# A change to a kernel

A Trainium2 kernel in Tile for eight cores. Each change is traced through the code before it is run; then its result is given, and at the end why.

## The inputs

From the reference program:

~~~python
kernel_name = 'mk_prb_d2_jaxref_r8_2960ca'
~~~

The reference program's inputs, by name, type and shape, before any split over the cores:

~~~text
L0_attn_hidden_states: bfloat16 [8, 256, 512]
L0_attn_qkv_w: bfloat16 [12288, 512]
L0_attn_out_w: bfloat16 [512, 4096]
L0_attn_gate_w: bfloat16 [4096, 512]
L0_attn_norm_w: bfloat16 [4096]
L0_ffn_router_w: bfloat16 [512, 16]
L0_ffn_router_b: bfloat16 [16]
L0_ffn_router_bias: bfloat16 [16]
L0_ffn_ew1: bfloat16 [16, 512, 128]
L0_ffn_eb1: bfloat16 [16, 128]
L0_ffn_ew2: bfloat16 [16, 512, 128]
L0_ffn_eb2: bfloat16 [16, 128]
L0_ffn_ew3: bfloat16 [16, 128, 512]
L0_ffn_eb3: bfloat16 [16, 512]
L0_ffn_sw1: bfloat16 [512, 256]
L0_ffn_sb1: bfloat16 [256]
L0_ffn_sw2: bfloat16 [512, 256]
L0_ffn_sb2: bfloat16 [256]
L0_ffn_sw3: bfloat16 [256, 512]
L0_ffn_sb3: bfloat16 [512]
L1_attn_Wqkv: bfloat16 [512, 384]
L1_attn_bqkv: bfloat16 [384]
L1_attn_Wo: bfloat16 [128, 512]
L1_attn_bo: bfloat16 [512]
L1_ffn_A: bfloat16 [64, 16, 512]
L1_ffn_B: bfloat16 [64, 512, 16]
L1_ffn_Wr: bfloat16 [64, 512]
~~~

## The kernel

This version passes the check below. Parts that the changes do not touch are left out, as marked.

~~~python
import numpy as np
import ml_dtypes
import concourse.bass as bass
from concourse import mybir
from concourse.masks import make_identity
from concourse.libnrt import PhysicalAddress, get_dma_mask_from_physical, logical_to_physical_core_id
BF = mybir.dt.bfloat16
F32 = mybir.dt.float32
AF = mybir.ActivationFunctionType
ALU = mybir.AluOpType
AX = mybir.AxisListType
RG = [list(range(8))]
ALL = ("core_a", "core_b", "hbm")
NE = 16
def input_shard_spec():
    return {
        "L0_attn_hidden_states": (ALL, None, None),
        "L0_attn_qkv_w": (ALL, None),
        "L0_attn_out_w": (None, ALL),
        "L0_attn_gate_w": (ALL, None),
        "L0_attn_norm_w": (ALL,),
    }
def _decay_table():
    heads, block_layers = 32, 32
    base = 1.0 / 2.0 ** (8.0 / heads)
    factor = 1.0 - 1 / (block_layers - 1 + 1e-05) + 1e-05
    slope = base ** (np.arange(heads, dtype=np.float64) + 1.0) * factor
    j = np.arange(128)[:, None]
    i = np.arange(128)[None, :]
    d0 = np.where(i >= j, np.exp(-slope[:, None, None] * np.maximum(i - j, 0)), 0.0)
    d1 = np.exp(-slope[:, None, None] * (128 + i - j))
    t = np.stack([d0, d1], axis=1)
    t = t.reshape(8, 4, 2, 128, 128).transpose(0, 3, 1, 2, 4)
    return np.ascontiguousarray(t).astype(ml_dtypes.bfloat16)
def _slot_table():
    t = np.zeros((16, 33), np.float32)
    t[:, 0:16] = np.arange(16)[:, None] < np.arange(16)[None, :]
    t[:, 16:32] = np.arange(16)[None, :]
    t[:, 32] = np.arange(16)
    return t.astype(ml_dtypes.bfloat16)
def kernel(tc, ins, outs):
    nc = tc.nc
    V, S, G, T, SY = nc.vector, nc.scalar, nc.gpsimd, nc.tensor, nc.sync
    x = ins["L0_attn_hidden_states"]
    out = outs[0]
    stab_d = nc.inline_tensor(_slot_table(), name="slot_tab")
    decay = nc.inline_tensor(_decay_table(), name="decay_tab")
    from contextlib import ExitStack
    with ExitStack() as es:
        P = lambda name, bufs=1: es.enter_context(tc.sbuf_pool(name=name, bufs=bufs))
        cst = P("cst")
        sb = P("sb")
        wk = P("wk", 2)
        wexp = P("wexp", 3)
        ps = es.enter_context(tc.psum_pool(name="ps", bufs=3))
        def pj():
            return ps.tile([128, 512], F32, name="pj", tag="pj", bufs=3)
        def pjT():
            return ps.tile([128, 1024], BF, name="pjT", tag="pj", bufs=3)
        xo = sb.tile([128, 2, 512], BF, name="xo")
        wnat = sb.tile([128, 12, 512], BF, name="wnat", tag="u16")
# ... lines 62 to 70 stand in the diff
        ones1 = cst.tile([128, 1], BF, name="ones1")
        V.memset(ones1[:], 1.0)
        onesb = cst.tile([16, 16], BF, name="onesb")
        V.memset(onesb[:], 1.0)
        mhalf = cst.tile([128, 1], F32, name="mhalf")
        V.memset(mhalf[:], -0.5)
        er = [sb.tile([128, 8 * 514], BF, name=f"er{t}") for t in range(2)]
        kv1 = sb.tile([128, 4, 4, 512], BF, name="kv1")
        rcv0 = sb.tile([128, 8, 514], BF, name="rcv0")
        every = [er[t][:, 0:4096].rearrange("p (r k i) -> p r k i", r=8, k=4) for t in range(2)]
        rcv = [rcv0[:], er[0][:].rearrange("p (r f) -> p r f", r=8)]
        allo = [kv1[:, 2 * t:2 * t + 2].rearrange("p a b d -> p (a b) d") for t in range(2)]
        cc = es.enter_context(tc.collective(replica_groups=RG, shared_outs=[er[0][:], er[1][:], rcv0[:], kv1[:]], sems=7))
        def layernorm(src, dst):
            st = wk.tile([128, 6], F32, name="lnst", tag="lnst")
            V.bn_stats(st[:], src)
            mv, rs = ln_tail(st[:])
            V.tensor_scalar(dst, src, mv[:, 0:1], rs[:], op0=ALU.subtract, op1=ALU.mult)
        def ln_tail(st):
            mv = wk.tile([128, 2], F32, name="lnmv", tag="lnmv")
            rs = wk.tile([128, 1], F32, name="lnrs", tag="lnrs")
            V.bn_aggr(mv[:], st)
            V.tensor_scalar(mv[:, 1:2], mv[:, 1:2], 1e-5, None, op0=ALU.add)
            G.tensor_tensor(rs[:], mv[:, 1:2], mhalf[:], op=ALU.pow)
            return mv, rs
# ... lines 96 to 102 stand in the diff
                T.transpose(pt[:, k * 128:(k + 1) * 128], xn[t][:, k::4], ident[:])
            V.tensor_copy(xnT[:, t].rearrange("p k i -> p (k i)"), pt[:, 0:512])
# ... lines 105 to 112 stand in the diff
        mask = sb.tile([128, 4, 2, 128], BF, name="mask")
        pid = nc.sync.partition_id()
        V.tensor_copy(mask[0:1, 0, 0, 0:1], xnT[0:1, 0, 0, 0:1])
        SY.dma_start(out=mask[:], in_=decay[bass.ds(pid, 1)].rearrange("o j h k i -> (o j) h k i"))
# ... lines 117 to 122 stand in the diff
        SY.dma_start(out=rbb[:, 0, :], in_=ins["L0_ffn_router_b"].rearrange("(o e) -> o e", o=1).broadcast_to([128, 16]))
        SY.dma_start(out=rbb[:, 1, :], in_=ins["L0_ffn_router_bias"].rearrange("(o e) -> o e", o=1).broadcast_to([128, 16]))
        rows = sb.tile([16, 128], BF, name="rows")
        V.memset(rows[:], 0.0)
        SY.dma_start(out=rows[0:4, :], in_=ins["L0_attn_norm_w"].rearrange("(a b) -> a b", b=128))
        SY.dma_start(out=rows[4:6, :], in_=ins["L0_ffn_sb1"].rearrange("(a b) -> a b", b=128))
        SY.dma_start(out=rows[6:8, :], in_=ins["L0_ffn_sb2"].rearrange("(a b) -> a b", b=128))
        SY.dma_start(out=rows[8:11, :], in_=ins["L1_attn_bqkv"].rearrange("(a b) -> a b", b=128))
        stab = sb.tile([16, 33], BF, name="stab")
        SY.dma_start(out=stab[:], in_=stab_d[:, :])
        eb12 = sb.tile([16, 2, 128], BF, name="eb12")
        SY.dma_start(out=eb12[:, 0, :], in_=ins["L0_ffn_eb1"][:, :])
        SY.dma_start(out=eb12[:, 1, :], in_=ins["L0_ffn_eb2"][:, :])
        sw12 = sb.tile([128, 2, 4, 256], BF, name="sw12", tag="sw12")
        SY.dma_start(out=sw12[:, 0], in_=ins["L0_ffn_sw1"].rearrange("(p k) e -> p k e", k=4))
        SY.dma_start(out=sw12[:, 1], in_=ins["L0_ffn_sw2"].rearrange("(p k) e -> p k e", k=4))
        sw3 = sb.tile([128, 2, 512], BF, name="sw3")
        SY.dma_start(out=sw3[:], in_=ins["L0_ffn_sw3"].rearrange("(c p) e -> p c e", p=128))
        eb3 = sb.tile([16, 512], BF, name="eb3")
        SY.dma_start(out=eb3[:], in_=ins["L0_ffn_eb3"][:, :])
# ... lines 143 to 156 stand in the diff
            if eng[0]:
                S.copy(o, i)
# ... lines 159 to 171 stand in the diff
                    for k in range(4):
# ... lines 173 to 178 stand in the diff
                for c in range(2):
                    for k in range(4):
                        T.transpose(pt[:, (c * 4 + k) * 128:(c * 4 + k + 1) * 128], gnat[:, hh * 2 + c, k::4], ident[:])
                evac(wg[:, 2 * hh:2 * hh + 2].rearrange("p a k o -> p (a k o)"), pt[:])
                yield
            pt = pjT()
# ... lines 185 to 190 stand in the diff
                    T.transpose(pt[:, m * 128:(m + 1) * 128], onat[:, m, h * 128:(h + 1) * 128], ident[:])
                V.tensor_scalar(wo[:, h, :], pt[:, 0:512], nws[:, h:h + 1], None, op0=ALU.mult)
                yield
        kT = [[sb.tile([128, 4, 512], BF, name=f"kT{c}")[:] for c in range(2)], [kv1[:, c] for c in range(2)]]
        vt = [[sb.tile([128, 4, 512], BF, name=f"vt{c}")[:] for c in range(2)], [kv1[:, 2 + c] for c in range(2)]]
        snd = [None, None]
        def proj_steps(p, c, st):
            rhs = [every[p][:, 4 * c:4 * c + 4, k, :] for k in range(4)]
# ... lines 199 to 228 stand in the diff
                for jc in range(p + 1):
                    psc = ps.tile([128, 512], F32, name="sc", tag="sc", bufs=2)
                    for b in range(4):
                        T.matmul(psc[:, b * 128:(b + 1) * 128], lhsT=kT[jc][c][:, h, b * 128:(b + 1) * 128],
                                 rhs=qT[:, h, b * 128:(b + 1) * 128], start=True, stop=True)
                    sm_t = wk.tile([128, 4, 128], BF, name="smt", tag=f"smt{jc}", bufs=2)
                    mk = mask[:, h, p - jc, :].rearrange("p (o i) -> p o i", o=1).broadcast_to([128, 4, 128])
# ... lines 236 to 241 stand in the diff
                        T.matmul(pat[:, b * 128:(b + 1) * 128], lhsT=vt[jc][c][:, b, h * 128:(h + 1) * 128],
                                 rhs=sms[jc][:, b, :], start=(jc == 0), stop=(jc == p))
                V.scalar_tensor_tensor(gd_t[:, h, :], gs[:, h, :], 1.0, pat[:], op0=ALU.add, op1=ALU.mult)
                sq = wk.tile([128, 512], BF, name="sq", tag="sq")
                S.activation(sq[:], pat[:], AF.Square)
                yield
                for b in range(4):
                    T.matmul(pss[:, b * 4 + h:b * 4 + h + 1], lhsT=sq[:, b * 128:(b + 1) * 128], rhs=ones1[:],
                             start=True, stop=True)
            sst = wk.tile([128, 4, 1], F32, name="sst", tag="sst")
            V.tensor_reduce(sst[:].rearrange("p b o -> p (b o)"), pss[:, 0:16].rearrange("p (b h) -> p b h", h=4),
                            axis=AX.X, op=ALU.add)
            hi = snd[p][:, 4 * c:4 * c + 4, 512:513]
# ... lines 255 to 264 stand in the diff
            cc.wait_inc(cc.sems[2 + p], inc, acquire=[rcv0[:] if p == 0 else er[0][:]])
        def weave(*gens):
            live = list(gens)
            while live:
                for g in list(live):
                    for _ in range(g[1]):
                        try:
                            next(g[0])
                        except StopIteration:
                            live.remove(g)
                            break
        def chain(*gens):
            for g in gens:
                yield from g
        gT = sb.tile([16, 2, 128], BF, name="gT")
        selb = sb.tile([16, 16], BF, name="selb")
        idi = sb.tile([1, 17], mybir.dt.int32, name="idi")
        bsl = sb.tile([128, 32], F32, name="bsl")
        def router_steps():
            for t in range(2):
                pr = pj()
                for k in range(4):
                    T.matmul(pr[:, 0:16], lhsT=xnT[:, t, k, :], rhs=rwt[:, k, :], start=(k == 0), stop=(k == 3))
                yield
                lg = wk.tile([128, 16], F32, name="lg", tag="lg")
                V.tensor_tensor(lg[:], pr[:, 0:16], rbb[:, 0, :], op=ALU.add)
                mx = wk.tile([128, 1], F32, name="mx", tag="mx")
                V.tensor_reduce(mx[:], lg[:], axis=AX.X, op=ALU.max, negate=True)
                ex = wk.tile([128, 16], F32, name="ex", tag="ex")
                sm = wk.tile([128, 1], F32, name="sm", tag="sm")
                S.activation(ex[:], lg[:], AF.Exp, bias=mx[:], accum_out=sm[:])
                rsm = wk.tile([128, 1], F32, name="rsm", tag="rsm")
                V.reciprocal(rsm[:], sm[:])
                sc = wk.tile([128, 16], F32, name="scr", tag="scr")
                V.scalar_tensor_tensor(sc[:], ex[:], rsm[:], rbb[:, 1, :], op0=ALU.mult, op1=ALU.add)
                gm = wk.tile([128, 8], F32, name="gm", tag="gm")
                V.memset(gm[:, 4:8], -3e38)
                V.tensor_reduce(gm[:, 0:4], sc[:].rearrange("p (g e) -> p g e", g=4), axis=AX.X, op=ALU.max)
                g8 = wk.tile([128, 8], F32, name="g8", tag="g8")
                V.max(g8[:], gm[:])
                pen = wk.tile([128, 4], F32, name="pen", tag="pen")
                V.tensor_scalar(pen[:], gm[:, 0:4], g8[:, 1:2], -3e38, op0=ALU.is_lt, op1=ALU.mult)
                sel = wk.tile([128, 16], F32, name="sel", tag="sel")
                V.tensor_tensor(sel[:].rearrange("p (g e) -> p g e", g=4), sc[:].rearrange("p (g e) -> p g e", g=4),
                                pen[:].rearrange("p (g o) -> p g o", o=1).broadcast_to([128, 4, 4]), op=ALU.add)
                s8 = wk.tile([128, 8], F32, name="s8", tag="s8")
                V.max(s8[:], sel[:])
                gt = wk.tile([128, 16], BF, name="gt", tag="gt")
                V.scalar_tensor_tensor(gt[:], sel[:], s8[:, 1:2], sc[:], op0=ALU.is_ge, op1=ALU.mult)
                yield
                pt = pjT()
                T.transpose(pt[0:16, 0:128], gt[:], ident[:])
                V.tensor_copy(gT[:, t, :], pt[0:16, 0:128])
            gTf = gT[:].rearrange("e t i -> e (t i)")
            nz = wk.tile([16, 256], BF, name="nz", tag="nz", bufs=1)
            cnt = wk.tile([16, 1], F32, name="cnt", tag="cnt", bufs=1)
            V.tensor_scalar(nz[:], gTf, 0.0, None, op0=ALU.not_equal, op1=ALU.add, accum_out=cnt[:])
            flag = wk.tile([16, 1], BF, name="flag", tag="flag", bufs=1)
            V.tensor_scalar(flag[:], cnt[:], 0.5, None, op0=ALU.is_gt)
            yield
            pm = pj()
            T.matmul(pm[0:16, 0:1], lhsT=stab[:, 0:16], rhs=flag[:], start=True, stop=True)
            T.matmul(pm[0:16, 1:2], lhsT=onesb[:], rhs=flag[:], start=True, stop=True)
            pms = wk.tile([16, 2], F32, name="pms", tag="pms", bufs=1)
            V.tensor_copy(pms[:], pm[0:16, 0:2])
            dd = wk.tile([16, 3], F32, name="dd", tag="dd", bufs=1)
            V.scalar_tensor_tensor(dd[:, 0:1], pms[:, 0:1], -2.0, pms[:, 1:2], op0=ALU.mult, op1=ALU.add)
            V.tensor_tensor(dd[:, 1:2], dd[:, 0:1], stab[:, 32:33], op=ALU.add)
            V.scalar_tensor_tensor(dd[:, 2:3], flag[:], 0.5, dd[:, 1:2], op0=ALU.is_lt, op1=ALU.mult)
            pos = wk.tile([16, 1], F32, name="pos", tag="pos", bufs=1)
            V.tensor_tensor(pos[:], dd[:, 2:3], pms[:, 0:1], op=ALU.add)
            V.tensor_scalar(selb[:], stab[:, 16:32], pos[:], None, op0=ALU.is_equal)
            yield
            pm = pj()
# ... lines 339 to 341 left out
            yield
            pm = pj()
# ... lines 344 to 346 left out
        base = [sb.tile([128, 512], F32, name=f"base{t}") for t in range(2)]
        for t in range(2):
            G.tensor_tensor(base[t][:], xo[:, t, :], brow[:, 0, :], op=ALU.add)
# ... lines 350 to 352 left out
        why = "slot order is a permutation of 0..15"
        def up(i, s, L, b1, b2):
            ph = pj()
            for w in range(2):
                for k in range(4):
                    T.matmul(ph[:, w * 256:(w + 1) * 256], lhsT=L(w, k), rhs=xnT[:, :, k, :], start=(k == 0), stop=(k == 3))
            s1 = wk.tile([128, 256], BF, name="s1", tag="s1", bufs=2)
            S.activation(s1[:], ph[:, 0:256], AF.Silu, bias=b1)
            if s is not None:
                pg = ps.tile([128, 512], F32, name="sc", tag="sc", bufs=2)
                T.matmul(pg[:, 0:256], lhsT=selb[:, s:s + 1].broadcast_to([16, 128]), rhs=gT[:].rearrange("e t i -> e (t i)"),
                         start=True, stop=True)
                s1g = wk.tile([128, 256], BF, name="s1g", tag="s1g", bufs=2)
                V.tensor_tensor(s1g[:], s1[:], pg[:, 0:256], op=ALU.mult)
            else:
                s1g = s1
            V.scalar_tensor_tensor(hga[:, i, :], ph[:, 256:512], b2, s1g[:], op0=ALU.add, op1=ALU.mult)
        def routed_up(i, s):
# ... lines 371 to 373 left out
            SY.dma_start(out=w12[:, 0], in_=ins["L0_ffn_ew1"][bass.ds(e, 1)].rearrange("o (p k) i -> (o p) k i", k=4))
            SY.dma_start(out=w12[:, 1], in_=ins["L0_ffn_ew2"][bass.ds(e, 1)].rearrange("o (p k) i -> (o p) k i", k=4))
            SY.dma_start(out=w3a[:, i, :], in_=ins["L0_ffn_ew3"][bass.ds(e, 1)].rearrange("o p i -> (o p) i"))
            up(i, s, lambda w, k: w12[:, w, k, :], bsl[:, s:s + 1], bsl[:, 16 + s:17 + s])
        def more(lo, hi):
            for s in range(lo, hi):
                routed_up(s - lo, s)
            for t in range(2):
                py = pj()
                for i in range(hi - lo):
                    T.matmul(py[:], lhsT=hga[:, i, t * 128:(t + 1) * 128], rhs=w3a[:, i, :], start=(i == 0), stop=(i == hi - lo - 1))
                V.tensor_tensor(base[t][:], py[:], base[t][:], op=ALU.add)
        def shared_steps():
            for c in range(2):
                up(NS + c, None, lambda w, k: sw12[:, w, k, c * 128:(c + 1) * 128], cols[:, 4 + c:5 + c], cols[:, 6 + c:7 + c])
                yield
        def expert_steps():
            for s in range(NS):
                routed_up(s, s)
                yield
            for t in range(2):
                py = pj()
                for c in range(2):
                    T.matmul(py[:], lhsT=hga[:, NS + c, t * 128:(t + 1) * 128], rhs=sw3[:, c, :], start=(c == 0), stop=False)
                T.matmul(py[:], lhsT=gT[:, t, :], rhs=eb3[:], start=False, stop=False)
                for s in range(NS):
                    T.matmul(py[:], lhsT=hga[:, s, t * 128:(t + 1) * 128], rhs=w3a[:, s, :], start=False, stop=(s == NS - 1))
                V.tensor_tensor(base[t][:], py[:], base[t][:], op=ALU.add)
                yield
        def rare_experts():
            nact = nc.values_load(idi[0:1, 16:17], min_val=0, max_val=16, skip_runtime_bounds_check_because="a count of 16 flags")
            with tc.If(nact > NS):
                more(NS, NS + 2)
                with tc.If(nact > NS + 2):
                    more(NS + 2, NS + 6)
                    more(NS + 6, NE)
        L1 = {}
        def l1_weights():
            w1o = sb.tile([128, 2048], BF, name="w1o", tag="sw12")
            L1["wq"] = w1o[:, 0:1536].rearrange("p (k e) -> p k e", k=4)
            L1["wo"] = w1o[:, 1536:2048]
            SY.dma_start(out=L1["wq"], in_=ins["L1_attn_Wqkv"].rearrange("(k p) e -> p k e", k=4))
            SY.dma_start(out=L1["wo"], in_=ins["L1_attn_Wo"][:, :])
            wrn = sb.tile([64, 512], BF, name="wrn", tag="xn0")
            SY.dma_start(out=wrn[:], in_=ins["L1_ffn_Wr"][:, :])
            an = []
            for rb, tg in enumerate(("gnat", "onat")):
                a = sb.tile([128, 4, 512], BF, name=f"anat{rb}", tag=tg)
                for z in range(2):
                    SY.dma_start(out=a[z * 64:(z + 1) * 64], in_=ins["L1_ffn_A"][:, z * 8 + rb * 4:z * 8 + rb * 4 + 4, :])
                an.append(a)
            bsb = sb.tile([128, 8192], BF, name="bsb", tag="u16")
            bn = ins["L1_ffn_B"].rearrange("k d r -> k (d r)")
            SY.dma_start(out=bsb[0:64, :], in_=bn)
            SY.dma_start(out=bsb[64:128, 0:8184], in_=bn[:, 8:8192])
            L1["bv"] = bsb[:].rearrange("p (d r) -> p d r", r=16)
            aT = sb.tile([128, 4, 8, 128], BF, name="aT")
            L1["aT"] = aT
            for rb in range(2):
                for kk in range(2):
                    pt = pjT()
                    for j in range(2):
                        for r in range(4):
                            T.transpose(pt[:, (j * 4 + r) * 128:(j * 4 + r + 1) * 128], an[rb][:, r, (kk * 2 + j) * 128:(kk * 2 + j + 1) * 128], ident[:])
                    for j in range(2):
                        evac(aT[:, kk * 2 + j, rb * 4:rb * 4 + 4].rearrange("p r o -> p (r o)"), pt[:, j * 512:(j + 1) * 512])
                    yield
            wrT = sb.tile([128, 4, 64], BF, name="wrT")
            L1["wr"] = wrT
            pt = pjT()
            for k in range(4):
                T.transpose(pt[:, k * 64:(k + 1) * 64], wrn[:, k * 128:(k + 1) * 128], ident[0:64, 0:64])
            evac(wrT[:].rearrange("p k o -> p (k o)"), pt[:, 0:256])
# ... lines 447 to 453 stand in the diff
            pas = []
            for z in range(2):
                pa = pj()
                for r in range(8):
                    T.matmul(pa[:, 0:256], lhsT=ident[:], rhs=rcv[t][:, r, z * 256:(z + 1) * 256],
                             start=(r == 0), stop=(r == 7))
                pas.append(pa)
            ss = wk.tile([128, 1], F32, name="ss", tag="ss")
            V.tensor_reduce(ss[:], rcv[t][:, :, 512:514], axis=AX.XY, op=ALU.add)
            rr = wk.tile([128, 1], F32, name="rr", tag="rr")
            V.tensor_scalar(ss[:], ss[:], 1.0 / 4096, 1e-5, op0=ALU.mult, op1=ALU.add)
            G.tensor_tensor(rr[:], ss[:], mhalf[:], op=ALU.pow)
            yield
            st = wk.tile([128, 2, 6], F32, name="lnst2", tag="lnst2")
            for z in range(2):
                bz = base[t][:, z * 256:(z + 1) * 256]
                V.scalar_tensor_tensor(bz, pas[z][:, 0:256], rr[:], bz, op0=ALU.mult, op1=ALU.add)
                V.bn_stats(st[:, z, :], bz)
            xn1 = wk.tile([128, 512], BF, name="xn1", tag="xn1")
            mv, rs = ln_tail(st[:])
            xT = wk.tile([128, 4, 128], BF, name="xT", tag="xT")
            xT1[t] = xT
            for z in range(2):
                V.tensor_scalar(xn1[:, z * 256:(z + 1) * 256], base[t][:, z * 256:(z + 1) * 256], mv[:, 0:1], rs[:],
                                op0=ALU.subtract, op1=ALU.mult)
            G.tensor_tensor(base[t][:], base[t][:], brow[:, 1, :], op=ALU.add)
            yield
            for z in range(2):
                pt = pjT()
                for k in range(2):
                    kk = 2 * z + k
                    T.transpose(pt[:, k * 128:(k + 1) * 128], xn1[:, kk * 128:(kk + 1) * 128], ident[:])
                (S.copy if z == 0 else V.tensor_copy)(xT[:, 2 * z:2 * z + 2].rearrange("p k i -> p (k i)"), pt[:, 0:256])
            yield
        def l1_router(t):
            xT = xT1[t]
            pr = ps.tile([128, 512], F32, name="op", tag="op", bufs=2)
            for k in range(4):
                T.matmul(pr[:, 0:64], lhsT=xT[:, k, :], rhs=L1["wr"][:, k, :], start=(k == 0), stop=(k == 3))
            scs = wk.tile([128, 64], F32, name="scs", tag="scs")
            V.tensor_copy(scs[:], pr[:, 0:64])
            m1 = wk.tile([128, 8], F32, name="m1", tag="m1")
            m2 = wk.tile([128, 8], F32, name="m2", tag="m2")
            tmp = wk.tile([128, 64], F32, name="tmp64", tag="tmp64")
            V.max(m1[:], scs[:])
            nm = wk.tile([128, 1], F32, name="nm", tag="nm")
            V.tensor_scalar(nm[:], m1[:, 0:1], -1.0, None, op0=ALU.mult)
            ee = wk.tile([128, 64], F32, name="ee", tag="ee")
            S.activation(ee[:], scs[:], AF.Exp, bias=nm[:])
            V.match_replace(tmp[:], m1[:], scs[:], -3e38)
            V.max(m2[:], tmp[:])
            yield
            em = wk.tile([128, 64], F32, name="em", tag="em")
            sg = wk.tile([128, 1], F32, name="sg", tag="sg")
            V.scalar_tensor_tensor(em[:], scs[:], m2[:, 7:8], ee[:], op0=ALU.is_ge, op1=ALU.mult, accum_out=sg[:])
            rg = wk.tile([128, 1], F32, name="rg", tag="rg")
            V.reciprocal(rg[:], sg[:])
            g2 = wk.tile([128, 2, 64], BF, name="g2", tag="g2")
# ... lines 512 to 518 stand in the diff
            V.tensor_copy(gTT[:], ptg[:, 0:128])
            yield
# ... lines 521 to 595 stand in the diff
                masks = [get_dma_mask_from_physical(q, phys[0]) for q in phys]
                pa = PhysicalAddress.from_phys(phys[0], node_id=arm.node_id_4)
                cc.remote_dma(allo[t][:, me, lo:hi], obf[t][:, lo:hi], remote_sem=sem, pid=pa.pnc, routing_id=arm.pa.rid,
                              dma_engine_mask=masks[me])
                if me == 0:
                    cc.wait_inc(sem, sum(bin(m).count("1") for m in masks), acquire=[allo[t][:, :, lo:hi]])
            SY.dma_start(out=oap[t][:, :, lo:hi], in_=allo[t][:, :, lo:hi])
        def opt(name):
            return ps.tile([128, 512], F32, name="op", tag="op", bufs=2)
# ... lines 605 to 626 stand in the diff
                    exchange(0)
# ... lines 628 to 654 stand in the diff
        for z in range(2):
            pw = opt("pw1") if z == 0 else ps.tile([128, 512], F32, name="at", tag="at", bufs=1)
            l1_lora_down(1, pw, z * 256, (z + 1) * 256, False)
# ... lines 658 to 662 stand in the diff
~~~

## The check

Each version is built for the chip and then run in the instruction-level simulator with its race detector on. The run must end, and the outputs must be finite and agree with the reference within bounds. A version can fail by a data race, a semaphore race, a deadlock, NaN or inf, wrong values, a read of memory that it has not written, or a refusal by the build. The simulator fills memory that was never written with NaN and refuses most reads of bytes that still belong to an earlier tile. Tile gives a tile its slot at its first write; tiles of one tag take their slots in the order in which the code first writes them, while other ready work may be reordered; a deadlock over slots is found when the kernel is built.

## Change 1, to the kernel above

~~~diff
--- before.py
+++ after.py
@@ -62,9 +62,7 @@
         qw = ins["L0_attn_qkv_w"].rearrange("(m p) d -> p m d", p=128)
         S.preload_act_table(AF.Silu)
         SY.dma_start(out=xo[:, 0, :], in_=x[0, 0:128, :])
-        SY.dma_start(out=wnat[:, 0:4, :], in_=qw[:, 0:4, :])
-        SY.dma_start(out=xo[:, 1, :], in_=x[0, 128:256, :])
-        for m in range(4, 12, 4):
+        for m in range(0, 8, 4):
             SY.dma_start(out=wnat[:, m:m + 4, :], in_=qw[:, m:m + 4, :])
         ident = cst.tile([128, 128], BF, name="ident")
         make_identity(nc, ident[:])
@@ -96,7 +94,7 @@
         xn = [sb.tile([128, 512], BF, name=f"xn{t}", tag=f"xn{t}") for t in range(2)]
         xnT = sb.tile([128, 2, 4, 128], BF, name="xnT")
         incs = []
-        for t in range(2):
+        def gather_half(t):
             layernorm(xo[:, t, :], xn[t][:])
             pt = pjT()
             for k in range(4):
@@ -105,8 +103,10 @@
             incs.append(cc.remote_dma_broadcast_einops(
                 every[t].rearrange("p r k i -> p r (k i)"), xnT[:, t].rearrange("p k i -> p (k i)"),
                 remote_sem=cc.sems[t], repeat="R P F -> S P R F"))
-        for t in range(2):
-            cc.wait_inc(cc.sems[t], incs[t], acquire=[er[t][:]])
+        gather_half(0)
+        cc.wait_inc(cc.sems[0], incs[0], acquire=[er[0][:]])
+        V.tensor_copy(wnat[0:1, 8, 0:1], xnT[0:1, 0, 0, 0:1])
+        SY.dma_start(out=wnat[:, 8:12, :], in_=qw[:, 8:12, :])
         gnat = sb.tile([128, 4, 512], BF, name="gnat", tag="gnat")
         V.tensor_copy(gnat[0:1, 0, 0:1], xnT[0:1, 0, 0, 0:1])
         SY.dma_start(out=gnat[:], in_=ins["L0_attn_gate_w"].rearrange("(m p) d -> p m d", p=128))
@@ -117,6 +117,8 @@
         onat = sb.tile([128, 4, 512], BF, name="onat", tag="onat")
         V.tensor_copy(onat[0:1, 0, 0:1], xnT[0:1, 0, 0, 0:1])
         SY.dma_start(out=onat[:], in_=ins["L0_attn_out_w"].rearrange("(m p) d -> p m d", p=128))
+        V.tensor_copy(xo[0:1, 1, 0:1], xnT[0:1, 0, 0, 0:1])
+        SY.dma_start(out=xo[:, 1, :], in_=x[0, 128:256, :])
         rwt = sb.tile([128, 4, 16], BF, name="rwt")
         SY.dma_start(out=rwt[:], in_=ins["L0_ffn_router_w"].rearrange("(p k) e -> p k e", k=4))
         rbb = sb.tile([128, 2, 16], BF, name="rbb")
@@ -143,14 +145,14 @@
         brow = sb.tile([128, 2, 512], BF, name="brow")
         SY.dma_start(out=brow[:, 0, :], in_=ins["L0_ffn_sb3"].rearrange("(o e) -> o e", o=1).broadcast_to([128, 512]))
         SY.dma_start(out=brow[:, 1, :], in_=ins["L1_attn_bo"].rearrange("(o e) -> o e", o=1).broadcast_to([128, 512]))
-        bvb = sb.tile([128, 128], BF, name="bvb")
-        SY.dma_start(out=bvb[:], in_=ins["L1_attn_bqkv"].rearrange("(o e) -> o e", o=1)[:, 256:384].broadcast_to([128, 128]))
         wqk = sb.tile([128, 8, 4, 128], BF, name="wqk")
         wv = sb.tile([128, 4, 4, 128], BF, name="wv")
         wg = sb.tile([128, 4, 4, 128], BF, name="wg")
         wo = sb.tile([128, 4, 512], BF, name="wo")
         cols = cst.tile([128, 16], F32, name="cols")
         nws = cst.tile([128, 4], F32, name="nws")
+        qb = cst.tile([128, 1], F32, name="qb")
+        scl = 1.0 / np.sqrt(128.0)
         eng = [0]
         def evac(o, i):
             eng[0] ^= 1
@@ -159,13 +161,14 @@
             else:
                 V.tensor_copy(o, i)
         def qkv_weights():
-            for h in range(4):
-                pt = pjT()
-                for c in range(2):
-                    for k in range(4):
-                        T.transpose(pt[:, (c * 4 + k) * 128:(c * 4 + k + 1) * 128], wnat[:, 3 * h + c, k::4], ident[:])
-                evac(wqk[:, 2 * h:2 * h + 2].rearrange("p a k o -> p (a k o)"), pt[:])
             for hh in range(2):
+                for h in (2 * hh, 2 * hh + 1):
+                    pt = pjT()
+                    for c in range(2):
+                        for k in range(4):
+                            T.transpose(pt[:, (c * 4 + k) * 128:(c * 4 + k + 1) * 128], wnat[:, 3 * h + c, k::4], ident[:])
+                    evac(wqk[:, 2 * h:2 * h + 2].rearrange("p a k o -> p (a k o)"), pt[:])
+                    yield
                 pt = pjT()
                 for c in range(2):
                     h = hh * 2 + c
@@ -173,6 +176,7 @@
                         T.transpose(pt[:, (c * 4 + k) * 128:(c * 4 + k + 1) * 128], wnat[:, 3 * h + 2, k::4], ident[:])
                 for c in range(2):
                     evac(wv[:, :, hh * 2 + c, :], pt[:].rearrange("p (c k o) -> p c k o", c=2, k=4)[:, c])
+                yield
         def other_weights():
             for hh in range(2):
                 pt = pjT()
@@ -185,6 +189,7 @@
             T.transpose(pt[:, 0:16], rows[:], ident[0:16, 0:16])
             V.tensor_copy(cols[:], pt[:, 0:16])
             V.tensor_scalar(nws[:], cols[:, 0:4], 0.5, None, op0=ALU.mult)
+            V.tensor_scalar(qb[:], cols[:, 8:9], float(scl), None, op0=ALU.mult)
             for h in range(4):
                 pt = pjT()
                 for m in range(4):
@@ -199,30 +204,37 @@
             qT = wk.tile([128, 4, 512], BF, name="qT", tag="qT")
             gs = wk.tile([128, 4, 512], BF, name="gs", tag="gs")
             st["q"], st["g"] = qT, gs
-            for b in range(4):
+            def vstep(b):
                 pv = pj()
                 for k in range(4):
                     T.matmul(pv[:], lhsT=every[p][:, 4 * c + b, k, :], rhs=wv[:, k].rearrange("p h o -> p (h o)"),
                              start=(k == 0), stop=(k == 3))
                 S.activation(vt[p][c][:, b, :], pv[:], AF.Silu)
-                yield
-            for h in range(4):
-                for w in range(2):
-                    pq = pj()
-                    for k in range(4):
-                        T.matmul(pq[:], lhsT=wqk[:, 2 * h + w, k, :], rhs=rhs[k], start=(k == 0), stop=(k == 3))
-                    S.activation((qT if w == 0 else kT[p][c])[:, h, :], pq[:], AF.Silu)
-                    yield
+            def qstep(h, w):
+                pq = pj()
+                for k in range(4):
+                    T.matmul(pq[:], lhsT=wqk[:, 2 * h + w, k, :], rhs=rhs[k], start=(k == 0), stop=(k == 3))
+                S.activation((qT if w == 0 else kT[p][c])[:, h, :], pq[:], AF.Silu)
+            def gstep(h):
                 pg = pj()
                 for k in range(4):
                     T.matmul(pg[:], lhsT=wg[:, h, k, :], rhs=rhs[k], start=(k == 0), stop=(k == 3))
                 S.activation(gs[:, h, :], pg[:], AF.Tanh, scale=0.5)
+            vs = [(vstep, b) for b in range(4)]
+            hs = [[(qstep, h, 0), (qstep, h, 1), (gstep, h)] for h in range(4)]
+            if (p, c) == (0, 0):
+                order = hs[0][:2] + hs[1][:2] + vs + [hs[0][2], hs[1][2]] + hs[2] + hs[3]
+            else:
+                order = vs + hs[0] + hs[1] + hs[2] + hs[3]
+            for f, *a in order:
+                f(*a)
                 yield
         def att_steps(p, c, st):
             if c == 0:
                 snd[p] = sb.tile([128, 8, 514], BF, name=f"snd{p}", tag="snd")
             qT, gs = st["q"], st["g"]
             gd_t = wk.tile([128, 4, 512], BF, name="gated", tag="gated", bufs=1)
+            last, pos = (p, c) == (1, 1), []
             pss = ps.tile([128, 512], F32, name="op", tag="op", bufs=2)
             for h in range(4):
                 sms = []
@@ -236,6 +248,12 @@
                     V.tensor_tensor(sm_t[:], psc[:].rearrange("p (b i) -> p b i", b=4), mk, op=ALU.mult)
                     sms.append(sm_t)
                 yield
+                if last and h == 3:
+                    for b in range(4):
+                        po = ps.tile([128, 512], F32, name="op", tag="op", bufs=2) if b == 0 else pj()
+                        for hh in range(3):
+                            T.matmul(po[:], lhsT=gd_t[:, hh, b * 128:(b + 1) * 128], rhs=wo[:, hh, :], start=(hh == 0), stop=False)
+                        pos.append(po)
                 pat = ps.tile([128, 512], F32, name="at", tag="at", bufs=1)
                 for b in range(4):
                     for jc in range(p + 1):
@@ -255,10 +273,10 @@
             V.tensor_copy(hi, sst[:])
             V.tensor_tensor(snd[p][:, 4 * c:4 * c + 4, 513:514], sst[:], hi, op=ALU.subtract)
             for b in range(4):
-                po = ps.tile([128, 512], F32, name="op", tag="op", bufs=2)
-                for h in range(4):
+                po = pos[b] if last else ps.tile([128, 512], F32, name="op", tag="op", bufs=2)
+                for h in range(3 if last else 0, 4):
                     T.matmul(po[:], lhsT=gd_t[:, h, b * 128:(b + 1) * 128], rhs=wo[:, h, :], start=(h == 0), stop=(h == 3))
-                S.copy(snd[p][:, 4 * c + b, 0:512], po[:])
+                (V.tensor_copy if last and b % 2 else S.copy)(snd[p][:, 4 * c + b, 0:512], po[:])
                 yield
         def exchange(p):
             inc = cc.remote_dma_broadcast_einops(rcv[p], snd[p][:], remote_sem=cc.sems[2 + p], rearrange="R P S F -> S P R F")
@@ -447,7 +465,7 @@
             yield
         q1 = sb.tile([128, 256], BF, name="q1")
         k1 = sb.tile([128, 256], BF, name="k1")
-        v1 = sb.tile([128, 2, 128], BF, name="v1")
+        vp = sb.tile([128, 2, 512], BF, name="vp")
         xT1 = [None, None]
         gTT1 = [None, None]
         def l1_front(t):
@@ -512,7 +530,7 @@
             V.tensor_scalar(g2[:], em[:].rearrange("p (o e) -> p o e", o=1).broadcast_to([128, 2, 64]), rg[:], 2.0,
                             op0=ALU.mult, op1=ALU.mult)
             yield
-            ptg = pjT()
+            ptg = ps.tile([128, 1024], BF, name="atT", tag="at", bufs=1)
             T.transpose(ptg[:, 0:128], g2[:].rearrange("p a b -> p (a b)"), ident[:])
             gTT = wk.tile([128, 128], BF, name="gTT", tag="gTT")
             gTT1[t] = gTT
@@ -521,75 +539,77 @@
         def l1_qkv(t):
             xT = xT1[t]
             wq1 = L1["wq"]
+            def proj(ps_, w):
+                for k in range(4):
+                    T.matmul(ps_, lhsT=wq1[:, k, w * 128:(w + 1) * 128], rhs=xT[:, k, :], start=(k == 0), stop=(k == 3))
+            pk = ps.tile([128, 512], F32, name="sc", tag="sc", bufs=2)
+            proj(pk[:, 0:128], 1)
+            S.activation(k1[:, t * 128:(t + 1) * 128], pk[:, 0:128], AF.Identity, bias=cols[:, 9:10])
+            yield
             pq = ps.tile([128, 512], F32, name="sc", tag="sc", bufs=2)
-            def qk(w):
-                for k in range(4):
-                    T.matmul(pq[:, w * 128:(w + 1) * 128], lhsT=wq1[:, k, w * 128:(w + 1) * 128], rhs=xT[:, k, :],
-                             start=(k == 0), stop=(k == 3))
-            qk(1)
-            qk(0)
-            for k in range(4):
-                T.matmul(pq[:, 256:384], lhsT=xT[:, k, :], rhs=wq1[:, k, 256:384], start=(k == 0), stop=(k == 3))
-            S.activation(k1[:, t * 128:(t + 1) * 128], pq[:, 128:256], AF.Identity, bias=cols[:, 9:10])
-            S.activation(q1[:, t * 128:(t + 1) * 128], pq[:, 0:128], AF.Identity, bias=cols[:, 8:9])
-            V.tensor_tensor(v1[:, t, :], pq[:, 256:384], bvb[:], op=ALU.add)
-            yield
-        ph1 = [None, None]
+            proj(pq[:, 0:128], 2)
+            proj(pq[:, 128:256], 0)
+            vT = wk.tile([128, 128], BF, name="vT", tag="vT")
+            S.activation(vT[:], pq[:, 0:128], AF.Identity, bias=cols[:, 10:11])
+            S.activation(q1[:, t * 128:(t + 1) * 128], pq[:, 128:256], AF.Identity, bias=qb[:], scale=float(scl))
+            yield
+            pv = ps.tile([128, 512], F32, name="op", tag="op", bufs=2)
+            T.matmul(pv[:], lhsT=vT[:], rhs=L1["wo"], start=True, stop=True)
+            S.copy(vp[:, t, :], pv[:])
+            yield
         hg1 = [None, None]
         def l1_lora_up(t):
-            phs = []
+            hg = wk.tile([128, 8, 128], BF, name="hg", tag="hg", bufs=1)
+            hg1[t] = hg
             for rb in range(2):
                 ph = pj()
                 for r in range(4):
                     for k in range(4):
                         T.matmul(ph[:, r * 128:(r + 1) * 128], lhsT=L1["aT"][:, k, rb * 4 + r, :], rhs=xT1[t][:, k, :],
                                  start=(k == 0), stop=(k == 3))
-                phs.append(ph)
-                yield
-            ph1[t] = phs
+                S.copy(hg[:, rb * 4:rb * 4 + 4, :].rearrange("p r i -> p (r i)"), ph[:])
+                yield
         def l1_lora_gate(t):
-            hg = wk.tile([128, 8, 128], BF, name="hg", tag="hg", bufs=1)
-            hg1[t] = hg
             for rb in range(2):
-                V.tensor_tensor(hg[:, rb * 4:rb * 4 + 4, :], ph1[t][rb][:].rearrange("p (r i) -> p r i", r=4),
-                                gTT1[t][:].rearrange("p (o i) -> p o i", o=1).broadcast_to([128, 4, 128]), op=ALU.mult)
+                hz = hg1[t][:, rb * 4:rb * 4 + 4, :]
+                V.tensor_tensor(hz, hz, gTT1[t][:].rearrange("p (o i) -> p o i", o=1).broadcast_to([128, 4, 128]), op=ALU.mult)
                 yield
         def l1_lora_down(t, pf, lo, hi, last):
             for r in range(8):
                 T.matmul(pf[:, 0:hi - lo], lhsT=hg1[t][:, r, :], rhs=L1["bv"][:, lo:hi, r], start=(r == 0), stop=(last and r == 7))
-        scl = 1.0 / np.sqrt(128.0)
+        rs1 = [None, None]
         def l1_att(t):
             pS = ps.tile([128, 512], F32, name="sc", tag="sc", bufs=2)
             T.matmul(pS[:, 0:256], lhsT=q1[:, t * 128:(t + 1) * 128], rhs=k1[:], start=True, stop=True)
-            mx = wk.tile([128, 1], F32, name="mx1", tag="mx1")
-            V.tensor_reduce(mx[:], pS[:, 0:256], axis=AX.X, op=ALU.max)
             nm = wk.tile([128, 1], F32, name="nm1", tag="nm1")
-            V.tensor_scalar(nm[:], mx[:], -scl, None, op0=ALU.mult)
+            V.tensor_reduce(nm[:], pS[:, 0:256], axis=AX.X, op=ALU.max, negate=True)
             pe = wk.tile([128, 256], BF, name="pe", tag="pe")
             sm = wk.tile([128, 1], F32, name="sm1", tag="sm1")
-            S.activation(pe[:], pS[:, 0:256], AF.Exp, bias=nm[:], scale=float(scl), accum_out=sm[:])
+            S.activation(pe[:], pS[:, 0:256], AF.Exp, bias=nm[:], accum_out=sm[:])
             yield
             rs = wk.tile([128, 1], F32, name="rs1", tag="rs1")
+            rs1[t] = rs
             V.reciprocal(rs[:], sm[:])
-            V.tensor_scalar(pe[:], pe[:], rs[:], None, op0=ALU.mult)
+            if t == 1:
+                V.tensor_scalar(pe[:], pe[:], rs[:], None, op0=ALU.mult)
             pt = pjT()
             for j in range(2):
                 T.transpose(pt[:, j * 128:(j + 1) * 128], pe[:, j * 128:(j + 1) * 128], ident[:])
             pT = wk.tile([128, 2, 128], BF, name="pT", tag="pT")
+            pT1[t] = pT
             V.tensor_copy(pT[:].rearrange("p j i -> p (j i)"), pt[:, 0:256])
             yield
-            po = ps.tile([128, 512], F32, name="at", tag="at", bufs=1)
+        pT1 = [None, None]
+        oap = out.rearrange("b (t p) d -> t p b d", t=2)
+        def l1_pv(t, pw, lo, hi, first):
             for j in range(2):
-                T.matmul(po[:, 0:128], lhsT=v1[:, j, :], rhs=pT[:, j, :], start=(j == 0), stop=(j == 1))
-            oT = wk.tile([128, 128], BF, name="oT", tag="oT")
-            oT1[t] = oT
-            V.tensor_copy(oT[:], po[:, 0:128])
-            yield
-        oT1 = [None, None]
-        oap = out.rearrange("b (t p) d -> t p b d", t=2)
+                T.matmul(pw[:, 0:hi - lo], lhsT=pT1[t][:, j, :], rhs=vp[:, j, lo:hi], start=(first and j == 0), stop=(j == 1))
         obf = [sb.tile([128, 512], BF, name=f"obf{t}") for t in range(2)]
         def finish(t, pw, lo, hi, sem):
-            V.tensor_tensor(obf[t][:, lo:hi], pw[:, 0:hi - lo], base[t][:, lo:hi], op=ALU.add)
+            if t == 0:
+                V.scalar_tensor_tensor(obf[t][:, lo:hi], pw[:, 0:hi - lo], rs1[t][:], base[t][:, lo:hi], op0=ALU.mult, op1=ALU.add)
+            else:
+                V.tensor_tensor(obf[t][:, lo:hi], pw[:, 0:hi - lo], base[t][:, lo:hi], op=ALU.add)
             for arm in tc.SwitchCoreId([mybir.EngineType.Pool]):
                 me = arm.logical % 8
                 phys = [logical_to_physical_core_id(arm.logical - me + r, arm.node_id_4) for r in range(8)]
@@ -605,22 +625,25 @@
         sts = {(p, c): {} for p in range(2) for c in range(2)}
         pr_ = lambda p, c: proj_steps(p, c, sts[p, c])
         at_ = lambda p, c: att_steps(p, c, sts[p, c])
-        qkv_weights()
         chunks = [(0, 0), (0, 1), (1, 0), (1, 1)]
-        ow = other_weights()
-        sides = [ow, chain(router_steps(), shared_steps()), chain(expert_steps()),
+        qw_, ow = qkv_weights(), other_weights()
+        for _ in range(2):
+            next(qw_)
+        sides = [chain(qw_, ow), chain(router_steps(), shared_steps()), chain(expert_steps()),
                  chain(l1_weights(), l1_front(0), l1_qkv(0))]
         prev = None
         for n, (p, c) in enumerate(chunks):
             pg, side = pr_(p, c), sides[n]
             if n == 3:
                 rare_experts()
-            for i in range(7):
-                if n > 0 or i > 3:
-                    next(side, None)
+            for i in range(10 if n == 0 else 7):
                 next(pg)
+                next(side, None)
                 if prev is not None:
                     next(prev, None)
+            if n == 0:
+                gather_half(1)
+                cc.wait_inc(cc.sems[1], incs[1], acquire=[er[1][:]])
             if prev is not None:
                 weave((prev, 1))
                 if n == 2:
@@ -628,27 +651,28 @@
             prev = at_(p, c)
             for h in range(3):
                 for _ in range(3):
-                    next(pg)
+                    if next(pg, 0) == 0:
+                        break
                     next(side, None)
                 next(prev)
                 next(prev)
             weave((pg, 1))
             if n < 3:
                 weave((side, 1))
+        weave((sides[3], 1))
         S.preload_act_table(AF.Exp)
-        weave((prev, 2), (chain(sides[3], l1_router(0)), 1))
+        weave((prev, 1))
         exchange(1)
-        weave((l1_lora_up(0), 1))
+        weave((l1_router(0), 1), (l1_lora_up(0), 1))
         weave((l1_lora_gate(0), 1))
         weave((l1_front(1), 1))
         pf0 = opt("pf0")
         l1_lora_down(0, pf0, 0, 512, True)
         V.tensor_tensor(base[0][:], pf0[:], base[0][:], op=ALU.add)
-        weave((chain(l1_router(1)), 1), (chain(l1_qkv(1), l1_att(0)), 1))
+        weave((l1_router(1), 1), (chain(l1_qkv(1), l1_att(0)), 2), (l1_lora_up(1), 1))
         pw0 = opt("pw0")
-        T.matmul(pw0[:], lhsT=oT1[0][:], rhs=L1["wo"], start=True, stop=True)
+        l1_pv(0, pw0, 0, 512, True)
         finish(0, pw0, 0, 512, cc.sems[4])
-        weave((l1_lora_up(1), 1))
         weave((l1_lora_gate(1), 1))
         weave((l1_att(1), 1))
         pw1 = []
@@ -658,5 +682,5 @@
             pw1.append(pw)
         for z in range(2):
             lo, hi = z * 256, (z + 1) * 256
-            T.matmul(pw1[z][:, 0:256], lhsT=oT1[1][:], rhs=L1["wo"][:, lo:hi], start=False, stop=True)
+            l1_pv(1, pw1[z], lo, hi, False)
             finish(1, pw1[z], lo, hi, cc.sems[5 + z])
~~~

### Trace

1. The hunks, in order.
 - Loads: `wnat` rows 0:4 and 4:8 at once; rows 8:12 and `xo[:, 1, :]` later, each behind a one-element `V.tensor_copy`.
 - `gather_half(t)`: half 0 early, half 1 after ten projection steps; `cc.sems[0]`, `cc.sems[1]`, `er[0]`, `er[1]`.
 - `bvb` removed; `qb` and `scl` added.
 - `qkv_weights` becomes a generator; `proj_steps` gets an order list.
 - `att_steps` for (1, 1): early `po` groups in one `op` bank and three `pj` banks.
 - `v1` becomes `vp` [128, 2, 512]; `ptg` moves to tag `at`.
 - `l1_qkv`, `l1_lora_up`, `l1_lora_gate`, `l1_att`, `l1_pv` and `finish` are rewritten; the main schedule changes.

2. Loads. Are all `wnat` rows loaded before use? `range(0, 8, 4)` gives 0:4 and 4:8, and the later DMA gives 8:12. Heads 0 and 1 read rows 0, 1, 3, 4; values read 2, 5 and 8, 11; heads 2 and 3 read 6, 7, 9, 10. Rows 8 to 11 are first read after the DMA in code order. The one-element copies write bytes that the DMA then overwrites, a tracked write after write. `xo[:, 1, :]` is written before `gather_half(1)` and before the `base` addition. Every row has its writer.

3. Gather order. Does `incs[1]` exist when read? `gather_half(1)` appends it on the line before `cc.wait_inc(cc.sems[1], incs[1], ...)`. Each core sends half 0 before it waits on `sems[0]`, so no core waits on something sent only after that wait. `er[1]` is first read by `proj_steps` at p = 1, n = 2; its wait stands at n = 0. `xnT[:, 1]` is first needed by the router, side 1 at n = 1.

4. First chunk by hand. Two `next(qw_)` calls make `wqk` for heads 0 and 1. The order is q0, k0, q1, k1, four v, g0, g1, then heads 2 and 3: 16 steps.
 - i = 0: q0; side makes `wv` for heads 0, 1.
 - i = 1, 2: k0, q1; side makes `wqk` for heads 2 and 3.
 - i = 3: k1; side makes `wv` for heads 2, 3.
 - i = 4: v0 reads all of `wv`, complete since i = 3; side makes `wg` 0:2.
 - i = 5: v1; side makes `wg` 2:4. i = 6: v2; side makes `cols`, `qb` and `wo` head 0.
 - i = 8, 9: g0, g1, with `wg` ready.
 Weights come before their readers everywhere.

5. The tail of that chunk. Six steps remain; h = 0 takes three (head 2), h = 1 three (head 3), and at h = 2 `next(pg, 0)` returns 0 and breaks. A live step yields None, and `None == 0` is false, so nothing breaks early. Attention heads 0 to 2 find their q, k, v, g written. For n > 0 the steps are 7 + 9 = 16, all live.

6. PSUM budget. `pj` 3 + `sc` 2 + `op` 2 + `at` 1 = 8 banks. `atT` is 1024 bf16 = 2048 bytes, one bank.

7. Can the early `po` groups deadlock over slots? At (1, 1) head 3, `pss` holds one `op` slot, `po` b = 0 takes the other, and b = 1 to 3 take all three `pj` slots. After the loop the code first runs `weave((sides[3], 1))`, then `weave((prev, 1))` alone, so no other `pj` or `op` tile is first written in between. Side 3 has 5 + 3 + 3 = 11 steps against 16 trips (the fifth `l1_weights` yield is the one printed at the hunk's start), so its `pv` in `op` comes before `pss` is first written at the third `next(prev)`. Earlier `pj` holders all have evacuations. `po` needs only `gd_t` heads 0 to 2, already produced. No cycle appears.

8. Are the split sums right? hh = 0 has `start=True`; the later `h = 3` matmul has `start=(h == 0)` false and `stop=True`. The Trainium skill (PSUM) says a starting matmul clears bits over its whole bank on the quadrants written; each `po` owns a bank, and `pss`, with its many starts, owns another. The partial sums survive.

9. `exchange(1)` writes peers' `er[0]`. Could a peer still be reading it? It follows the wait on `sems[2]`, and a peer's `snd[0]` depends on both p = 0 attentions, which use every q, k, v and g output. The reordering inside `proj_steps` removes none of those reads from the chain. `allo` likewise stays behind `exchange(1)`: `pT1[0]` needs both halves of `k1`, and the second half needs `l1_front(1)`.

10. L1 values. `vT` is [d, token] with bias `cols[:, 10:11]`, row 10 of `rows`, the third 128 entries of `bqkv`. The matmul with `L1["wo"]` gives v·Wo, [token, 512], in one bank. q = scl·x + scl·bias agrees with the old scaling, and `negate=True` gives minus the maximum. For t = 0, `finish` multiplies `pw0`, attention only, by `rs1[0]`; `pf0` was already added into `base[0]`. For t = 1, `pe` is normalised and accumulates onto the LoRA sum with `start=False`. `scalar_tensor_tensor` has one PSUM tensor input, which is allowed.

11. In-place LoRA gate. `hg` has one buffer. `l1_lora_up(1)` first writes it after `l1_lora_down(0)` in code order, so the slot is released by then. `gTT1[t]` is set before each gate call. One extra bf16 rounding is small.

12. Third weave: trip 1 runs k1 and q1/`vT`; trip 2 runs `pv` into `vp`, then `l1_att(0)` scores. `xT1[1]` was set by `l1_front(1)`. `ptg` in `at` follows the released `pat`, and `pw1` z = 1 follows `ptg`. The `sc` tiles rotate through two slots, each with its reader.

13. Names: `v1`, `bvb`, `oT1`, `ph1` have no printed reader left. `pT1` and `rs1` are bound before use. SBUF grows by `vp` 2048 − 512, `vT` 512, minus `bvb` 256 and `oT` 512, about 1.3 KB; the total depends on omitted lines and cannot be formed.

14. Forecast: a pass. The riskiest access is the early `po` taking all of `pj` and the second `op` slot; `weave((sides[3], 1))` before the lone `weave((prev, 1))` closes it. Residual risk is SBUF space and unseen lines.

Verdict before the run: it passes the check (chance of passing: 85 in 100).

### Result

The version passed the check.

## Why change 1 passed

A near version read memory that it had not written, or went out of bounds:

~~~text
concourse.bass_interp.WorkerFailure: Worker process crashed during simulation: 1 (exit code 1), 2 (exit code 1), 3 (exit code 1), 4 (exit code 1), 5 (exit code 1), 6 (exit code 1), 7 (exit code 1), 8 (exit code 1)
Worker 1 raised RuntimeError: Attempt to read data for sbuf tensor cols_197 (id: 38) accessed memory that's uninitialized
(The other workers' errors are in this exception's `raised`, and on stderr.)
~~~

From that version to this one:

~~~diff
--- before.py
+++ after.py
@@ -152,4 +152,6 @@
         cols = cst.tile([128, 16], F32, name="cols")
         nws = cst.tile([128, 4], F32, name="nws")
+        qb = cst.tile([128, 1], F32, name="qb")
+        scl = 1.0 / np.sqrt(128.0)
         eng = [0]
         def evac(o, i):
@@ -188,4 +190,5 @@
             V.tensor_copy(cols[:], pt[:, 0:16])
             V.tensor_scalar(nws[:], cols[:, 0:4], 0.5, None, op0=ALU.mult)
+            V.tensor_scalar(qb[:], cols[:, 8:9], float(scl), None, op0=ALU.mult)
             for h in range(4):
                 pt = pjT()
@@ -464,7 +467,4 @@
         k1 = sb.tile([128, 256], BF, name="k1")
         vp = sb.tile([128, 2, 512], BF, name="vp")
-        qb = cst.tile([128, 1], F32, name="qb")
-        scl = 1.0 / np.sqrt(128.0)
-        V.tensor_scalar(qb[:], cols[:, 8:9], float(scl), None, op0=ALU.mult)
         xT1 = [None, None]
         gTT1 = [None, None]
~~~

The place most easily broken is the order in which the code first writes `cols` and reads it. `other_weights()` is a generator, as it was before the change, and its body runs only when `next(side, None)` reaches it inside the first chunk. `cols` is written there by `V.tensor_copy(cols[:], pt[:, 0:16])`.

The near version read `cols[:, 8:9]` in top-level code, beside `vp`. That code runs while the kernel is traced, before the main schedule advances any generator. In program order the read therefore had no earlier write to depend on, and the simulator's message names exactly this tensor: `cols_197` "accessed memory that's uninitialized".

In the passing version the same `V.tensor_scalar(qb[:], cols[:, 8:9], ...)` stands two lines after the copy, in the same generator step, so a tracked read after write orders it. `qb` and `scl` are created earlier, beside `nws`, so the names exist when the step runs. Its reader, `l1_qkv`, sits in side 3 at the earliest, long after side 0 is drained.

The rule comes from the message and the code: Tile gives a read a read-after-write dependency only on a write that the code has already issued. The message names no instruction, but the two versions differ only in where the `qb` and `scl` lines stand, and the `qb` line is the only read of `cols` among them, so it is the reader.

On a chip. No chip run of this version is shown, and a pass in the simulator leaves that open.

The trace in hindsight. The forecast was right. Step 4 came closest to deciding it: it places "`cols`, `qb` and `wo` head 0" in one side step at i = 6, before any reader, and step 7 counts the three steps of the first `l1_qkv` within side 3. Neither asks what a top-level `qb` line would have read. Step 7 stands on a recount: `pss` is first written after the second `yield` of `att_steps`, so at the third `next(prev)`, when side 3 has had 7 + 3 + 3 = 13 trips for its 11 steps. The full drain by `weave((sides[3], 1))` also precedes the early `po` groups. Step 9 leaves out why `exchange(1)` follows the wait on `sems[2]`: `cc.wait_inc` as called here executes nothing and holds this core's later accesses to `rcv0`, so the order comes through `l1_front(0)`, whose matmuls read `rcv0` into `pj` tiles that the code writes before the `pj` tiles of the last `po` groups. Step 12's "Third weave" is the fourth after `exchange(1)`; its contents are right. The run settles the doubt about SBUF space and about slots in the build.

To carry over. When setup code becomes a generator, or a read of its results is added, check that every read of a tile it writes is issued after the step that writes it, including reads in plain code between function definitions.
